# A change to a kernel

A Trainium2 kernel in raw Bass. Each change is traced through the code before it is run; then its result is given, and at the end why.

## The inputs

From the reference program:

~~~python
kernel_name = 'mk_xattn_ffn_d1_seqx_r4_665f51'
~~~

The reference program's inputs, by name, type and shape:

~~~text
x: float32 [16, 256, 256]
ctx_1024: float32 [16, 256, 256]
L0_xattn_Wq: float32 [256, 256]
L0_xattn_bq: float32 [256]
L0_xattn_Wk: float32 [256, 256]
L0_xattn_bk: float32 [256]
L0_xattn_Wv: float32 [256, 256]
L0_xattn_bv: float32 [256]
L0_ffn_Wg: float32 [256, 8]
L0_ffn_W1: float32 [8, 256, 1024]
L0_ffn_b1: float32 [8, 1024]
L0_ffn_W2: float32 [8, 1024, 256]
L0_ffn_b2: float32 [8, 256]
~~~

## The kernel

This version passes the check below. Parts that the changes do not touch are left out, as marked.

~~~python
import math
from contextlib import ExitStack
import numpy as np
import concourse.bass as bass
from concourse import mybir
F32 = mybir.dt.float32
F16 = mybir.dt.float16
BF16 = mybir.dt.bfloat16
I32 = mybir.dt.int32
ALU = mybir.AluOpType
ACT = mybir.ActivationFunctionType
AX = mybir.AxisListType
P = 128
def build(nc, x_d, ctx_d, wq_d, bq_d, wk_d, bk_d, wv_d, bv_d, wg_d, w1_d, b1_d, w2_d, b2_d, out_d):
    B, S, D = x_d.shape
    E, _, FF = w1_d.shape
    N = B * S
    K = max(N * 2 // E, 1)
    NT = N // P
    TP = 4
    NP = NT // TP
    PAIR = TP * P
    DC = D // P
    FC = FF // P
    KT = K // P
    SC = S // P
    EPS = 1e-5
    XS = 4.0
    AS = 16.0
    QS = XS * AS
    PS = 4096.0
    LIFT = PS * QS
    FS = 256.0
    SCORE = 1.0 / (XS * QS * math.sqrt(D))
    HI_ROUNDS, LO_ROUNDS = 8, 7
    LO_BITS = 2 * LO_ROUNDS
    STEP = [float(4 ** (HI_ROUNDS - 1 - r)) for r in range(HI_ROUNDS)] + [4.0 ** -(r + 1) for r in range(LO_ROUNDS)]
    ROUNDS = len(STEP)
    HOTS = 4
    KEEP = 5
    EARLY = 4
    ST_X1 = 4
    NOWHERE = float(N)
    LAST = B * S // P // 4 - 2
    with ExitStack() as stack:
        def sb(name, shape, dt=F32):
            return stack.enter_context(nc.sbuf_tensor(name, shape, dt))
        def sem(name):
            return stack.enter_context(nc.semaphore(name))
        rows_d = nc.dram_tensor("rows_d", [N, D + E], F32).ap()
# ... lines 51 to 74 left out
        m_w = [sb(f"m_w{i}", [P, DC, D], F16) for i in "hl"]
# ... lines 76 to 80 left out
        ctx = sb("ctx", [P, 2, TP, D])
        xn = sb("xn", [P, TP, D])
        xn2 = sb("xn2", [P, 2, TP, D])
        xrow = sb("xrow", [P, TP, 2, D], F16)
        st12 = sb("st12", [P, 2, 2, 6]); st1, st2 = st12[:, 0], st12[:, 1]; st2L = sb("st2L", [P, 2, 2, 6])
        rstd12 = sb("rstd12", [P, 2, TP]); rstd1, rstd2 = rstd12[:, 0], rstd12[:, 1]; nmr1 = sb("nmr1", [P, TP])
        rstd2L = sb("rstd2L", [P, 2, TP]); nmr2L = sb("nmr2L", [P, 2, TP])
        xT = [sb(f"xT{i}", [P, DC, PAIR], F16) for i in "hl"]
        cT = [sb(f"cT{i}", [P, DC, PAIR], F16) for i in "hl"]
        gT = [sb(f"gT{i}", [P, DC, PAIR], F16) for i in "hl"]
        v = [sb(f"v{i}", [P, 2, TP, D], F16) for i in "hl"]
        prob = sb("prob", [P, TP, S])
        pT = [sb(f"pT{i}", [P, SC, PAIR], F16) for i in "hl"]
# ... lines 94 to 97 left out
        HT = NT // 2
# ... lines 99 to 120 left out
        hi_e = sb("hi_e", [P, NT])
        oneh = sb("oneh", [P, NT, P], BF16)
        inhi = sb("inhi", [P, NT, KT])
        val = sb("val", [P, NT, 2, KT], BF16)
        idp = sb("idp", [P, 2, KT])
        ids = sb("ids", [P, KT], I32)
        ids_s = sb("ids_s", [P, KT], I32)
# ... lines 128 to 132 left out
        w1 = [sb(f"w1{i}", [P, DC, FF], F16) for i in "hl"]
        w2 = [sb(f"w2{i}", [P, FC, D], F16) for i in "hl"]
# ... lines 135 to 148 left out
        x2T = yo[:].rearrange("p t d -> p (t d)").bitcast(F16)[:, 0:4 * PAIR].rearrange("p (c k) -> p c k", c=4)
        bank = [stack.enter_context(nc.psum_tensor(f"bank{i}", [P, 2, 512], F32)) for i in range(4)]
        A_, B_, C_, D_ = bank
        rowT16 = [a.bitcast(F16)[:, 0:4 * P] for a in (C_[:, 0, :], C_[:, 1, :], D_[:, 1, :], C_[:, 0, :])]
        names = """ld_x0 ld_x1 ld_wqk ld_wv ld_wg ld_b ld_bv ld_b2 ld_c0 ld_c1 const0 const1 const2 const3 and_s same_s
            w_hi_s w_lo_s b_tr b_col wqk_tr wq_sum_s bq_s wq_off_s wqc_s wqc_hi wqc_lo wk_hi wk_lo
            m_mm m_hi m_lo u_mm ub_s wgc_s
            ln1_st var_s rstd_s ln1_mr ln1_nmr xn_rdy xbv wg_hi_s wg_lo_s
            x_tr x_hi x_lo c_tr c_hi c_lo g_mm g_hi g_lo v_mm v_hi v_lo
            s_mm s_max s_nb s_exp s_ri p_tr p_hi p_lo o_mm o_ev
            ln2_st late_st late_var late_rstd ln2_nmr xn2_pool xn2_rdy row_hi row_lo row_t st_x1 st_xn
            x2_tr x2_ev l_mm l_ev
            gate_r st_gate key_tr key_ev srch_c kint_s khi_s klo_s krel_s thr_s thr3_s srch_cmp srch_act srch_mm t12i_s tshl_s kth_s half_s
            kq_s kq_mm above_s tot_s pref_mm pos_a pos_s split_i early_s
# ... lines 163 to 167 left out
        def phase_a(body):
            for n in range(NP + 2):
                body(n, n)
        def runs(n, k, shift):
            return 0 <= k - shift < NP
        LD_X, LD_C = (s["ld_x0"], s["ld_x1"]), (s["ld_c0"], s["ld_c1"])
        def landed(n):
            return 16 * (n // 2 + 1)
        def half(a, h):
            return a[:, :, h * 2 * P:(h + 1) * 2 * P]
        def by_half(b, h):
            return b[:, h, :].rearrange("p (c k) -> p c k", c=2)
        def tiles(n):
            return bass.ds(n * TP, TP)
        @block.sync
        def _(sp):
# ... lines 184 to 189 left out
            for i in range(2):
                if i:
                    sp.wait_ge(LD_C[0], landed(0))
                sp.dma_start(ctx[:, i], cv[:, i * TP:(i + 1) * TP, :]).then_inc(LD_C[i], 16)
                sp.dma_start(xres[:, i * TP:(i + 1) * TP, :], xv[:, i * TP:(i + 1) * TP, :]).then_inc(LD_X[i], 16)
            sp.dma_start(bv_bc[:], bv_d.partition_broadcast(P)).then_inc(s["ld_bv"], 16)
            def body(n, k):
                if n + 2 < NP:
                    sp.wait_ge(s["c_tr"], n + 1)
                    sp.dma_start(ctx[:, n % 2], cv[:, tiles(n + 2), :]).then_inc(LD_C[n % 2], 16)
                    sp.wait_ge(s["ln1_st"], 2 * (n + 1))
                    sp.dma_start(xres[:, tiles(n + 2), :], xv[:, tiles(n + 2), :]).then_inc(LD_X[n % 2], 16)
                if k == 3:
                    sp.dma_start(w1r[:, :, :], w1_d[0].rearrange("(c p) f -> p c f", p=P)).then_inc(s["ld_w1"], 16)
                if k == NP - 2:
                    sp.dma_start(w2r[:, :, :], w2_d[0].rearrange("(c p) f -> p c f", p=P)).then_inc(s["ld_w2"], 16)
                if runs(n, k, 2):
                    sp.wait_ge(s["row_lo"], TP * (n - 1))
                    if n - 2 < LAST:
                        if n >= 3:
                            sp.wait_ge(s["l_mm"], n - 2)
                        for t in range(TP):
                            sp.dma_start_transpose(x2T[:, :, t * P:(t + 1) * P], xrow[:, t].rearrange("p a d -> p (a d)")).then_inc(s["row_t"], 16)
                    sp.dma_start(rv[:, tiles(n - 2), 0:D], xrow[:].rearrange("p t a d -> p t (a d)").bitcast(F32)).then_inc(s["st_xn"], 16)
            phase_a(body)
            sp.wait_ge(s["gate_r"], 1)
            sp.dma_start(rv[:, :, D:D + E], gate[:, :, :]).then_inc(s["st_gate"], 16)
            sp.wait_ge(s["o_ev"], TP * NP)
            for i in range(ST_X1):
                sp.dma_start(ov[:, i * NT // ST_X1:(i + 1) * NT // ST_X1, :], xres[:, i * NT // ST_X1:(i + 1) * NT // ST_X1, :]).then_inc(s["st_x1"], 16)
            for e in range(E):
                sp.dma_start(b2_bc[:, e, :], b2_d[e, :].partition_broadcast(P)).then_inc(s["ld_b2"], 16)
            def rows_T(e, first):
                for h, (gat, ext) in enumerate((("gat_a", "ext_a"), ("gat_b", "ext_b"))):
                    if first and h == 0:
                        continue
                    sp.wait_ge(s[gat], 8 * KT * (e + h))
                    if not first:
                        sp.wait_ge(s["h_mm"], 2 * FC * (e - 1) + FC * (h + 1))
                    for t in range(h * KT // 2, (h + 1) * KT // 2):
                        sp.dma_start_transpose(exT[:, :, t * P:(t + 1) * P], ex16[:, t, 0:2 * D]).then_inc(s[ext], 16)
            def next_w1(e):
                sp.wait_ge(s["w1_lo_s"], 4 * e)
                sp.dma_start(w1r[:, :, :], w1_d[e].rearrange("(c p) f -> p c f", p=P)).then_inc(s["ld_w1"], 16)
# ... lines 234 to 240 left out
                    next_w1(e + 1)
            sp.wait_ge(s["sc_done"], 16 * KT * E)
            sp.wait_ge(s["st_x1"], 16 * ST_X1)
            sp.wait_ge(s["st_xn"], 16 * NP)
            sp.wait_ge(s["st_gate"], 16)
        @block.gpsimd
        def _(pool):
# ... lines 248 to 268 left out
            def pairs_of(a, h=None):
                v4 = a[:].rearrange("p (a b) -> p a b", a=2)
                return v4 if h is None else v4[:, h:h + 1]
            def scales(i, first, second):
# ... lines 273 to 285 left out
                if first:
                    pool.tensor_tensor(pairs_of(nmr1), st1[:, :, 1:6:3], rstd1.rearrange("p (a b) -> p a b", a=2), ALU.mult).then_inc(s["ln1_mr"], 1)
                    pool.wait_ge(s["ln1_mr"], i + 1)
                    pool.tensor_scalar(nmr1[:], nmr1[:], -1.0, XS, ALU.mult, ALU.add).then_inc(s["ln1_nmr"], 1)
            def late_rstd(m):
                i = m - LAST
                pool.wait_ge(s["late_st"], 2 * (i + 1))
                pool.tensor_scalar(pairs_of(rstd2L[:, i]), st2L[:, i, :, 2:6:3], 1.0 / (D * XS * XS), EPS / (XS * XS), ALU.mult, ALU.add).then_inc(s["late_var"], 1)
                pool.wait_ge(s["late_var"], i + 1)
                pool.tensor_tensor(rstd2L[:, i], rstd2L[:, i], mhalf[:, 0], ALU.pow).then_inc(s["late_rstd"], 1)
            def add_bv(n):
                pool.wait_ge(s["xn_rdy"], TP * (n + 1))
                pool.tensor_tensor(xres[:, tiles(n), :], xres[:, tiles(n), :], bv_bc[:].unsqueeze(1).broadcast_to([P, TP, D]), ALU.add).then_inc(s["xbv"], 1)
            def split_rows(m, meanwhile=None):
                if m >= 1:
                    pool.wait_ge(s["st_xn"], 16 * m)
                    pool.wait_ge(s["row_t"], 16 * TP * min(m, LAST))
                if m < LAST:
                    pool.tensor_copy(xrow[:, :, 0, :], xn2[:, m % 2]).then_inc(s["row_hi"], TP)
                else:
                    for t in range(TP):
                        pool.tensor_copy(xrow[:, t, 0, :], xn2[:, m % 2, t]).then_inc(s["row_hi"], 1)
                if meanwhile:
                    meanwhile(m + 1)
                pool.wait_ge(s["row_hi"], TP * (m + 1))
                if m < LAST:
                    pool.tensor_tensor(xrow[:, :, 1, :], xn2[:, m % 2], xrow[:, :, 0, :], ALU.subtract).then_inc(s["row_lo"], TP)
                else:
                    for t in range(TP):
                        pool.tensor_tensor(xrow[:, t, 1, :], xn2[:, m % 2, t], xrow[:, t, 0, :], ALU.subtract).then_inc(s["row_lo"], 1)
            def normed_rows(m):
                for t in range(TP):
                    pool.tensor_scalar(xn2[:, m % 2, t], xres[:, m * TP + t], st2[:, t // 2, 1 + 3 * (t % 2):2 + 3 * (t % 2)], rstd2[:, t:t + 1],
                                       ALU.subtract, ALU.mult).then_inc(s["xn2_pool"], 1)
                pool.wait_ge(s["xn2_pool"], TP * (m + 1))
                split_rows(m)
            pool.wait_ge(s["const1"], 5)
# ... lines 323 to 336 left out
            def body(n, k):
                if 1 <= n < NP:
                    scales(n + 1, n + 1 < NP, n >= 2)
                if runs(n, k, 2) and n - 2 < LAST:
                    normed_rows(n - 2)
                if runs(n, k, -1):
                    add_bv(n + 1)
                if n == NP:
                    late_rstd(LAST)
                    pool.wait_ge(s["xn2_rdy"], TP)
                    split_rows(LAST, late_rstd)
                if n == NP + 1:
                    pool.wait_ge(s["xn2_rdy"], 2 * TP)
                    split_rows(LAST + 1)
            phase_a(body)
            rows_out = out_d.rearrange("b s d -> (b s) d")
            def gather(e, first, second=False):
                pool.wait_ge(s["ids_s_"], e + 1)
                if second:
                    pool.wait_ge(s["ex_tr"], KT // 2)
                    pool.wait_ge(s["ext_b"], 8 * KT)
                elif not first:
                    pool.wait_ge(s["ext_a"], 8 * KT * (e - 1))
                    pool.wait_ge(s["ext_b"], 8 * KT * e)
                if not first:
                    pool.wait_ge(s["ge_s"], e)
                    pool.wait_ge(s["tick_g"], e)
                pool.tensor_tensor(pool_tick[:, 0:1], eps[:, 0:1], eps[:, 0:1], ALU.add).then_inc(s["tick_g"], 1)
                for t in range(KT):
                    pool.indirect_dma_start(out=ex[:, t, :], out_offset=None, in_=rows_d,
                                            in_offset=bass.IndirectOffsetOnAxis(ap=ids[:, t:t + 1], axis=0)
                                            ).then_inc(s["gat_b" if t >= KT // 2 else f"gat_{t}" if first else "gat_a"], 16)
            def scatter(e, first):
                if not first:
                    pool.wait_ge(s["sc_done"], 16 * KT * e)
                for t in range(KT):
                    pool.wait_ge(s["y_o"], KT * e + t + 1)
                    if not first:
                        pool.wait_ge(s["tick_s"], KT * (e - 1) + t + 1)
                    pool.tensor_tensor(pool_tick[:, t + 1:t + 2], eps[:, 0:1], eps[:, 0:1], ALU.add).then_inc(s["tick_s"], 1)
                    pool.indirect_dma_start(out=rows_out, out_offset=bass.IndirectOffsetOnAxis(ap=ids_s[:, t:t + 1], axis=0),
                                            in_=yo[:, t, :], in_offset=None, compute_op=ALU.add).then_inc(s["sc_done"], 16)
            pool.wait_ge(s["st_xn"], 16 * NP)
            pool.wait_ge(s["st_gate"], 16)
            gather(0, True)
            pool.wait_ge(s["st_x1"], 16 * ST_X1)
            gather(1, False, True)
            scatter(0, True)
# ... lines 385 to 389 left out
        def _(act):
            def hi(dst, src, mm, done, count, scale=1.0, bias=0.0, func=ACT.Identity):
                act.wait_ge(s[mm], count)
                act.activation(dst, src, func, bias=bias, scale=scale).then_inc(s[done], 1)
            def apply_ln1(n):
                act.wait_ge(s["ln1_nmr"], n + 1)
                if n:
                    act.wait_ge(s["x_tr"], n)
                for t in range(TP):
                    act.activation(xn[:, t, :], xres[:, n * TP + t], ACT.Identity,
                                   bias=nmr1[:, t:t + 1], scale=rstd1[:, t:t + 1]).then_inc(s["xn_rdy"], 1)
            def apply_ln2(m):
                act.wait_ge(s["ln2_nmr"], m - LAST + 1)
                act.wait_ge(s["row_lo"], TP * (m - 1))
                for t in range(TP):
                    act.activation(xn2[:, m % 2, t], xres[:, m * TP + t], ACT.Identity,
                                   bias=nmr2L[:, m - LAST, t:t + 1], scale=rstd2L[:, m - LAST, t:t + 1]).then_inc(s["xn2_rdy"], 1)
            def x1_evict(m):
                for h in range(2):
                    act.wait_ge(s["x2_tr"], 2 * (m - LAST) + h + 1)
                    act.activation(half(x1T[m - LAST], h), by_half(C_, h), ACT.Copy).then_inc(s["x2_ev"], 1)
            def evict_v(n):
                if n < NP - 1:
                    act.wait_ge(s["v_mm"], n + 1)
                    act.activation(v[0][:, n % 2], D_[:].rearrange("p a (b d) -> p (a b) d", d=D), ACT.Identity).then_inc(s["v_hi"], 1)
                else:
                    for h in range(2):
                        act.wait_ge(s["v_mm"], n + 1 + h)
                        act.activation(v[0][:, n % 2, 2 * h:2 * h + 2], D_[:, h, :].rearrange("p (b d) -> p b d", d=D), ACT.Identity).then_inc(s["v_hi"], 1)
            def w1_hi(e, c):
                act.activation(w1[0][:, c], w1r[:, c], ACT.Copy, scale=FS).then_inc(s["w1_hi_s"], 1)
            act.dma_start(brow[NB1:NB1 + DC, :], bq_d.rearrange("(f p) -> f p", p=P)).then_inc(s["ld_b"], 16)
            act.dma_start(brow[NB1 + DC:NB1 + 2 * DC, :], bk_d.rearrange("(f p) -> f p", p=P)).then_inc(s["ld_b"], 16)
# ... lines 423 to 425 left out
            act.wait_ge(s["b_tr"], 1)
            act.activation(bcol[:], A_[:, 1, 0:NB1 + 2 * DC], ACT.Copy).then_inc(s["b_col"], 1)
            hi(wkT[0].rearrange("p c d -> p (c d)"), B_[:, 1, :], "wqk_tr", "wk_hi", 2, scale=AS)
            hi(wqcT[0], wqc, "wqc_s", "wqc_hi", DC)
            hi(w_hi[:], w_raw[:, 2], "ld_wv", "w_hi_s", 16, scale=AS)
            hi(cT[0][:], C_[:], "c_tr", "c_hi", 1, scale=XS)
            hi(m_w[0][:].rearrange("p c d -> p (c d)"), A_[:, 0, :], "m_mm", "m_hi", 1, scale=1.0 / AS)
            apply_ln1(0)
            evict_v(0)
            def body(n, k):
                if runs(n, k, 0):
                    hi(xT[0][:], C_[:], "x_tr", "x_hi", n + 1)
                    if k == 0:
                        act.wait_ge(s["ub_s"], 1)
                    for c in range(DC):
                        act.wait_ge(s["g_mm"], DC * n + c + 1)
                        act.activation(gT[0][:, c, :], A_[:, c, :], ACT.Identity, bias=ub[:, c:c + 1]).then_inc(s["g_hi"], 1)
                if k == 0:
                    act.wait_ge(s["ld_wg"], 16)
                    act.activation(wg16[:, :, 0:E], wg[:], ACT.Copy, scale=AS).then_inc(s["wg_hi_s"], 1)
                    act.wait_ge(s["const2"], 5)
                if n == NP - 1:
                    evict_v(n)
                if runs(n, k, 1):
                    for h in range(2):
                        hi(half(pT[0], h), by_half(B_, h), "p_tr", "p_hi", 2 * (n - 1) + h + 1, scale=PS / LIFT)
                if runs(n, k, -1):
                    apply_ln1(n + 1)
                if runs(n, k, 0) and 0 < n < NP - 1:
                    evict_v(n)
                if runs(n, k, -1):
                    hi(cT[0][:], B_[:], "c_tr", "c_hi", n + 2, scale=XS)
                if n in (NP - 3, NP - 2):
                    act.wait_ge(s["ld_w1"], 16)
                    w1_hi(0, n - (NP - 3))
                if k >= NP:
                    x1_evict(n - 2)
                    if n == NP:
                        act.activation(act_tick[:], eps[:, 0:1], ACT.Sigmoid)
                    apply_ln2(n - 2)
                if runs(n, k, 0):
                    if k != 0:
                        act.wait_ge(s["p_tr"], 2 * n)
                        act.wait_ge(s["s_ri"], n)
                    for h in range(2):
                        act.wait_ge(s["s_max"], 2 * n + h + 1)
                        act.activation(nbias[:, 2 * h:2 * h + 2], nmax[:, 2 * h:2 * h + 2], ACT.Identity, bias=lift[:], scale=SCORE).then_inc(s["s_nb"], 1)
                        act.wait_ge(s["s_nb"], 2 * n + h + 1)
                        for t in range(2 * h, 2 * h + 2):
                            act.activation(prob[:, t, :], D_[:, t // 2, (t % 2) * S:(t % 2 + 1) * S], ACT.Exp,
                                           bias=nbias[:, t:t + 1], scale=SCORE,
                                           accum_out=rsum[:, t:t + 1]).then_inc(s["s_exp"], 1)
# ... lines 478 to 540 left out
        def _(dve):
            def stats(n, st, a, h):
                dve.bn_stats(st[:, h, :], xres[:, n * TP + 2 * h:n * TP + 2 * h + 2, :].rearrange("p t d -> p d t")).then_inc(s[a + "_st"], 1)
            def lo(dst, src, hi_, ready, count, done, scale=None):
                dve.wait_ge(s[ready], count)
                if scale is None:
                    dve.tensor_tensor(dst, src, hi_, ALU.subtract).then_inc(s[done], 1)
                else:
                    dve.scalar_tensor_tensor(dst, src, scale, hi_, ALU.mult, ALU.subtract).then_inc(s[done], 1)
            def w1_lo(e, j):
                c, cols = j // 2, slice((j % 2) * (FF // 2), (j % 2 + 1) * (FF // 2))
                dve.wait_ge(s["w1_hi_s"], DC * e + c + 1)
                dve.scalar_tensor_tensor(w1[1][:, c, cols], w1r[:, c, cols], FS, w1[0][:, c, cols],
                                         ALU.mult, ALU.subtract).then_inc(s["w1_lo_s"], 1)
            def search_constants():
                dve.wait_ge(s["const2"], 1)
                dve.tensor_scalar(apart[:], apart[:], E - 1, None, ALU.bitwise_and).then_inc(s["and_s"], 1)
                dve.wait_ge(s["and_s"], 1)
                dve.tensor_scalar(same16[:], apart[:], 0.0, None, ALU.is_equal).then_inc(s["same_s"], 1)
                dve.wait_ge(s["same_s"], 1)
                dve.wait_ge(s["const1"], 6)
                dve.tensor_tensor(order16[:, 0], same16[:], before16[:], ALU.mult).then_inc(s["early_s"], 1)
                dve.tensor_copy(order16[:, 1:4], same16[:, :].unsqueeze(1).broadcast_to([P, 3, P])).then_inc(s["early_s"], 1)
                dve.tensor_scalar(half16[:], same16[:], -0.5, None, ALU.mult).then_inc(s["half_s"], 1)
            search_constants()
            dve.wait_ge(s["wqk_tr"], 1)
            dve.tensor_reduce(wq_sum[:], B_[:, 0, :].rearrange("p (c d) -> p c d", c=DC), AX.X, ALU.add).then_inc(s["wq_sum_s"], 1)
            dve.wait_ge(s["b_col"], 1)
            dve.tensor_scalar(bq256[:], bcol[:, NB1:NB1 + DC], 1.0 / D, None, ALU.mult).then_inc(s["bq_s"], 1)
# ... lines 570 to 573 left out
            for c in range(DC):
                dve.tensor_scalar(wqc[:, c, :], B_[:, 0, c * D:(c + 1) * D], wq_off[:, c:c + 1], AS, ALU.add, ALU.mult).then_inc(s["wqc_s"], 1)
            lo(wkT[1].rearrange("p c d -> p (c d)"), B_[:, 1, :], wkT[0].rearrange("p c d -> p (c d)"), "wk_hi", 1, "wk_lo", AS)
            dve.wait_ge(s["wqc_s"], DC)
            lo(wqcT[1], wqc, wqcT[0], "wqc_hi", 1, "wqc_lo")
            lo(w_lo[:], w_raw[:, 2], w_hi[:], "w_hi_s", 1, "w_lo_s", AS)
            dve.wait_ge(LD_X[0], landed(0))
            for h in range(2):
                stats(0, st1, "ln1", h)
            lo(cT[1][:], C_[:], cT[0][:], "c_hi", 1, "c_lo", XS)
            lo(m_w[1][:].rearrange("p c d -> p (c d)"), A_[:, 0, :], m_w[0][:].rearrange("p c d -> p (c d)"), "m_hi", 1, "m_lo", 1.0 / AS)
            def small_results():
                dve.wait_ge(s["u_mm"], 1)
                dve.tensor_scalar(ub[:], A_[:, 1, P:P + DC], XS, None, ALU.mult).then_inc(s["ub_s"], 1)
                dve.wait_ge(s["ub_s"], 1)
            def body(n, k):
                def next_stats():
                    dve.wait_ge(s["ln1_nmr"], n + 1)
                    dve.wait_ge(LD_X[(n + 1) % 2], landed(n + 1))
                    for h in range(2):
                        stats(n + 1, st1, "ln1", h)
                def low_v():
                    if n < NP - 1:
                        lo(v[1][:, n % 2], D_[:].rearrange("p a (b d) -> p (a b) d", d=D), v[0][:, n % 2], "v_hi", n + 1, "v_lo")
                    else:
                        for h in range(2):
                            lo(v[1][:, n % 2, 2 * h:2 * h + 2], D_[:, h, :].rearrange("p (b d) -> p b d", d=D),
                               v[0][:, n % 2, 2 * h:2 * h + 2], "v_hi", n + 1 + h, "v_lo")
                def x1_stats(h):
                    m = n - 1
                    if m < LAST:
                        if h == 0 and n >= 2:
                            dve.wait_ge(s["xn2_pool"], TP * (n - 1))
                        st, name = st2, "ln2_st"
                    else:
                        st, name = st2L[:, m - LAST], "late_st"
                    dve.wait_ge(s["o_ev"], TP * m + 2 * h + 2)
                    dve.bn_stats(st[:, h, :], xres[:, m * TP + 2 * h:m * TP + 2 * h + 2, :].rearrange("p t d -> p d t")).then_inc(s[name], 1)
                def late_scale(m):
                    i = m - LAST
                    dve.wait_ge(s["late_rstd"], i + 1)
                    r2, n2 = (a.rearrange("p (a b) -> p a b", a=2) for a in (rstd2L[:, i], nmr2L[:, i]))
                    dve.wait_ge(s["late_rstd"], i + 1)
                    dve.scalar_tensor_tensor(n2, st2L[:, i, :, 1:6:3], -1.0, r2, ALU.mult, ALU.mult).then_inc(s["ln2_nmr"], 1)
                def late_logit(m):
                    i = m - LAST
                    src = (D_[:, 1, 0:TP * E], B_[:, 0, 0:TP * E])[i]
                    dve.wait_ge(s["l_mm"], NP - i)
                    dve.scalar_tensor_tensor(logit[:, tiles(m), :], src.rearrange("p (t e) -> p t e", e=E), AS,
                                             rstd2L[:, i].unsqueeze(2).broadcast_to([P, TP, E]), ALU.mult, ALU.mult).then_inc(s["l_ev"], 1)
                def add_attended(t):
                    if t % 2 == 0:
                        dve.wait_ge(s["o_mm"], TP * (n - 1) + t + 2)
                    xt = xres[:, (n - 1) * TP + t]
                    dve.scalar_tensor_tensor(xt, A_[:, t // 2, (t % 2) * D:(t % 2 + 1) * D], rinv[:, t:t + 1], xt,
                                             ALU.mult, ALU.add).then_inc(s["o_ev"], 1)
                def row_max():
                    for h in range(2):
                        dve.wait_ge(s["s_mm"], 2 * n + h + 1)
                        if n:
                            dve.wait_ge(s["s_nb"], 2 * n)
                        dve.tensor_reduce(nmax[:, 2 * h:2 * h + 2], D_[:, h, :].rearrange("p (b k) -> p b k", k=S), AX.X, ALU.max, negate=True).then_inc(s["s_max"], 1)
                if runs(n, k, -1):
                    next_stats()
# ... lines 638 to 640 left out
                if runs(n, k, 0):
                    lo(xT[1][:], C_[:], xT[0][:], "x_hi", n + 1, "x_lo")
                    for c in range(DC):
                        dve.wait_ge(s["g_hi"], DC * n + c + 1)
                        dve.scalar_tensor_tensor(gT[1][:, c, :], A_[:, c, :], ub[:, c:c + 1], gT[0][:, c, :],
                                                 ALU.add, ALU.subtract).then_inc(s["g_lo"], 1)
                if n == NP - 1:
                    low_v()
                if runs(n, k, 1):
                    for h in range(2):
# ... lines 651 to 661 left out
                    dve.wait_ge(s["xbv"], n)
                    for t in range(TP):
                        add_attended(t)
                if runs(n, k, -1):
                    lo(cT[1][:], B_[:], cT[0][:], "c_hi", n + 2, "c_lo", XS)
                if n == NP:
                    for h in range(2):
                        x1_stats(h)
                if 0 <= n - 3 < LAST:
                    src = D_ if n == NP else C_
                    dve.wait_ge(s["l_mm"], n - 2)
                    dve.tensor_reduce(logit[:, tiles(n - 3), :], src[:, 0, 0:2 * TP * E].rearrange("p (t a e) -> p t e a", a=2, e=E),
                                      AX.X, ALU.add).then_inc(s["l_ev"], 1)
# ... lines 675 to 692 left out
            def w1_lo_piece(i):
                c, cols = i // 4, slice((i % 4) * (FF // 4), (i % 4 + 1) * (FF // 4))
                if i == 0:
                    dve.wait_ge(s["w1_hi_s"], DC)
                w = dve.scalar_tensor_tensor(w1[1][:, c, cols], w1r[:, c, cols], FS, w1[0][:, c, cols], ALU.mult, ALU.subtract)
                if i % 2:
                    w.then_inc(s["w1_lo_s"], 1)
# ... lines 700 to 773 left out
            def onehot(j):
                part = slice(NT // HOTS * j, NT // HOTS * (j + 1))
                dve.tensor_tensor(oneh[:, part].rearrange("p t (k o) -> p t k o", o=2),
                                  iota16[:].rearrange("p (k o) -> p k o", o=2).unsqueeze(1).broadcast_to([P, NT // HOTS, P // 2, 2]),
                                  lo_e[:, part].unsqueeze(2).broadcast_to([P, NT // HOTS, P // 2, 2]),
                                  ALU.is_equal).then_inc(s["hot_s"], 1)
            def read_list(e, first, from_=D_):
                dve.wait_ge(s["id_mm"], e + 1)
                if not first:
                    dve.wait_ge(s["ids_s_"], e)
                dve.tensor_copy(idp[:], from_[:, 0, 0:2 * KT].rearrange("p (a t) -> p a t", a=2)).then_inc(s["id_ev"], 1)
            def ids_of(e, first):
                dve.wait_ge(s["id_ev"], e + 1)
                if not first:
                    dve.wait_ge(s["idss_s"], e)
                dve.scalar_tensor_tensor(ids[:], idp[:, 0, :], float(P), idp[:, 1, :], ALU.mult, ALU.add).then_inc(s["ids_s_"], 1)
# ... lines 790 to 802 left out
            def b1_of(e, first):
                if not first:
                    dve.wait_ge(s["h_hi"], 2 * FC * e)
                dve.tensor_copy(b1e[:], bcol[:, bass.ds(e * FC, FC)]).then_inc(s["b1e_s"], 1)
# ... lines 807 to 870 left out
        def _(pe):
            def pairs(out, lhs, rhs, chunks):
                terms = [(a, b, c) for c in range(chunks) for a, b in ((0, 0), (0, 1), (1, 0))]
                for i, (a, b, c) in enumerate(terms):
                    last = pe.matmul(out, lhs(a, c), rhs(b, c), start=i == 0, stop=i == len(terms) - 1)
                return last
            def transposes(out, src, t0, t1):
                for t in range(t0, t1):
                    for c in range(DC):
                        last = pe.transpose(out[:, c, t * P:(t + 1) * P], src[:, t, c * P:(c + 1) * P], ident[:])
                return last
            def x_transposes(n):
                for h in range(2):
                    pe.wait_ge(s["xn_rdy"], TP * n + 2 * h + 2)
                    last = transposes(C_, xn, 2 * h, 2 * h + 2)
                last.then_inc(s["x_tr"], 1)
            def half_T(out, src, h):
                for t in range(2):
                    for c in range(2):
                        last = pe.transpose(out[:, h, (2 * c + t) * P:(2 * c + t + 1) * P],
                                            src[:, 2 * h + t, c * P:(c + 1) * P], ident[:])
                return last
            def keep_awake(out, moving, times):
                for _ in range(times):
                    pe.matmul(out, before16[:], moving, start=True, stop=True)
# ... lines 896 to 905 left out
            NR = NB1 + 2 * DC
# ... lines 907 to 917 left out
            def small_products():
                pe.wait_ge(s["b_col"], 1)
                for d in range(DC):
                    for e in range(DC):
                        last = pe.matmul(A_[:, 1, P + d:P + d + 1], wqc[:, e, d * P:(d + 1) * P], bcol[:, NB1 + DC + e:NB1 + DC + e + 1],
                                         start=e == 0, stop=e == DC - 1)
                last.then_inc(s["u_mm"], 1)
            def project_g(n):
                pe.wait_ge(s["c_lo"], n + 1)
                if n == 0:
                    pe.wait_ge(s["m_lo"], 1)
                    pe.wait_ge(s["ub_s"], 1)
                if n >= 2:
                    pe.wait_ge(s["o_ev"], TP * (n - 1))
                for e in range(DC):
                    pairs(A_[:, e, :], lambda a, d: m_w[a][:, d, e * P:(e + 1) * P],
                          lambda b, d: cT[b][:, d, :], DC).then_inc(s["g_mm"], 1)
            def transpose_p(n):
                for h in range(2):
                    pe.wait_ge(s["s_exp"], TP * (n - 1) + 2 * h + 2)
                    half_T(B_, prob, h).then_inc(s["p_tr"], 1)
            def project_v(n):
                if n == 0:
                    pe.wait_ge(s["w_lo_s"], 1)
                    pe.wait_ge(s["c_lo"], 1)
                for t in range(TP):
                    last = pairs(D_[:, t // 2, (t % 2) * D:(t % 2 + 1) * D], lambda a, d: cT[a][:, d, t * P:(t + 1) * P],
                                 lambda b, d: wsp[b][:, d, :], DC)
                    if t == TP - 1 or n == NP - 1 and t == 1:
                        last.then_inc(s["v_mm"], 1)
            def router(m):
                pe.wait_ge(s["row_t"], 16 * TP * (m + 1))
                pe.wait_ge(s["wg_lo_s"], 1)
                to = C_
                if m + 3 < NP:
                    pe.wait_ge(s["x_lo"], m + 4)
                else:
                    pe.wait_ge(s["s_exp"], TP * NP)
                    to = D_
                for t in range(TP):
                    for c in range(2 * DC):
                        last = pe.matmul(to[:, 0, t * 2 * E:(t + 1) * 2 * E], x2T[:, c, t * P:(t + 1) * P], wg16[:, c % DC, :],
                                         start=c == 0, stop=c == 2 * DC - 1)
                last.then_inc(s["l_mm"], 1)
            def attend(n):
                pe.wait_ge(s["v_lo"], n if n < NP else n + 1)
                if n < NP:
                    pe.wait_ge(s["g_lo"], DC * (n + 1))
                for t in range(TP):
                    if t % 2 == 0:
                        pe.wait_ge(s["p_lo"], 2 * (n - 1) + t // 2 + 1)
                    pairs(A_[:, t // 2, (t % 2) * D:(t % 2 + 1) * D], lambda a, c: pT[a][:, c, t * P:(t + 1) * P],
                          lambda b, c: v[b][:, (n - 1) % 2, (t // SC) * SC + c, :], SC).then_inc(s["o_mm"], 1)
            def transpose_ctx(n):
                pe.wait_ge(LD_C[(n + 1) % 2], landed(n + 1))
                if n:
                    pe.wait_ge(s["p_lo"], 2 * n)
                transposes(B_, ctx[:, (n + 1) % 2], 0, TP).then_inc(s["c_tr"], 1)
            def score(n):
                pe.wait_ge(s["g_lo"], DC * (n + 1))
                pe.wait_ge(s["x_lo"], n + 1)
                for t in range(TP):
                    if t == 0 or n == NP - 1 and t == 2:
                        pe.wait_ge(s["v_lo"], n + 1 + t // 2)
                    b0 = (t // SC) * S
                    last = pairs(D_[:, t // 2, (t % 2) * S:(t % 2 + 1) * S], lambda a, e: xT[a][:, e, t * P:(t + 1) * P],
                                 lambda b, e: gT[b][:, e, b0:b0 + S], DC)
                    if t % 2 == 1:
                        last.then_inc(s["s_mm"], 1)
            def transpose_x(n):
                if n >= 3:
                    pe.wait_ge(s["l_ev"], n - 2)
                x_transposes(n + 1)
            def x1_transposes(m):
                if m == LAST:
                    pe.wait_ge(s["l_ev"], LAST - 1)
                    pe.wait_ge(s["wgc_s"], 1)
                else:
                    pe.wait_ge(s["x2_ev"], 2)
                for h in range(2):
                    pe.wait_ge(s["o_ev"], TP * m + 2 * h + 2)
                    half_T(C_, xres[:, m * TP:(m + 1) * TP], h).then_inc(s["x2_tr"], 1)
            def router_sums():
                pe.wait_ge(s["ld_wg"], 16)
                pe.wait_ge(s["const1"], 6)
                for d in range(DC):
                    last = pe.matmul(C_[:, 1, 0:E], onesf[:], wg[:, d, :], start=d == 0, stop=d == DC - 1)
                last.then_inc(s["u_mm"], 1)
# ... lines 1006 to 1018 left out
            def body(n, k):
                if k == 0:
                    project_v(0)
                    small_products()
                    x_transposes(0)
                if runs(n, k, 0):
                    project_g(n)
                if runs(n, k, 1):
                    transpose_p(n)
                if runs(n, k, 0) and k != 0:
                    project_v(n)
                if n == NP:
                    x1_transposes(LAST)
                    late_router(LAST, 0)
                if n == NP - 1:
                    score(n)
                if runs(n, k, 1):
                    attend(n)
                if runs(n, k, -1):
                    transpose_ctx(n)
                if 0 <= n - 3 < LAST:
                    router(n - 3)
                if n == NP - 1:
                    router_sums()
                if runs(n, k, 0) and n < NP - 1:
                    score(n)
                if runs(n, k, -1):
                    transpose_x(n)
                if n == NP:
                    x1_transposes(LAST + 1)
                    late_router(LAST + 1, 0)
                    late_router(LAST + 1, 1)
                    late_router(LAST, 1)
# ... lines 1052 to 1081 left out
            def list_part(e, j):
                if j == 0:
                    pe.wait_ge(s["val_s"], 2 * (e + 1))
                pe.wait_ge(s["hot_s"], HOTS * e + j + 1)
                for t in range(NT // HOTS * j, NT // HOTS * (j + 1)):
                    last = pe.matmul(D_[:, 0, 0:2 * KT], oneh[:, t], val[:, t].rearrange("p a j -> p (a j)"),
                                     start=t == 0, stop=t == NT - 1)
                if j == HOTS - 1:
                    last.then_inc(s["id_mm"], 1)
            def list_of(e, first):
                if not first:
                    pe.wait_ge(s["id_ev"], e)
                for j in range(HOTS):
                    list_part(e, j)
            def row_transposes(t):
                pe.wait_ge(s[f"gat_{t}"], 16)
                if t == 3:
                    pe.wait_ge(s["ex0_act"], 1)
                for c in range(4):
                    last = pe.transpose(rowT16[t][:, c * P:(c + 1) * P], ex16[:, t, c * P:(c + 1) * P], ident16[:])
                last.then_inc(s["ex_tr"], 1)
            def early_unit(f, q):
                cols = slice(q * 256, (q + 1) * 256)
                return pairs(bank[f // 2][:, f % 2, cols], lambda a, c: w1[a][:, c, f * P:(f + 1) * P],
                             lambda b, c: exT[:, DC * b + c, cols], DC)
# ... lines 1107 to 1155 left out
INS = ["x", "ctx_1024", "L0_xattn_Wq", "L0_xattn_bq", "L0_xattn_Wk", "L0_xattn_bk", "L0_xattn_Wv", "L0_xattn_bv",
       "L0_ffn_Wg", "L0_ffn_W1", "L0_ffn_b1", "L0_ffn_W2", "L0_ffn_b2"]
def kernel(**inputs):
# ... lines 1159 to 1162 left out
    for name in INS:
        a = np.ascontiguousarray(inputs[name])
        arrays[f"in_{name}"] = a
        args.append(nc.dram_tensor(f"in_{name}", a.shape, mybir.dt.from_np(a.dtype), kind="ExternalInput").ap())
    out = nc.dram_tensor("out", inputs["x"].shape, F32, kind="ExternalOutput").ap()
# ... lines 1168 to 1171 left out
~~~

## The check

Each version is built for the chip and then run in the instruction-level simulator with its race detector on. The run must end, and the outputs must be finite and agree with the reference within bounds. A version can fail by a data race, a semaphore race, a deadlock, NaN or inf, wrong values, a read of memory that it has not written, or a refusal by the build. The simulator fills memory that was never written with NaN and refuses most reads of bytes that still belong to an earlier tile. The race detector takes semaphore waits and drains, with what follows from them, as order. Queue order serves between TensorE's matmuls and transposes, except in the row-tile case below; on another engine it does not order a compute instruction's write after an earlier compute instruction's read, whatever the distance. It also counts as data races, when nothing orders them, two engines on one PSUM bank and 32-partition quadrant, reads included; two matmuls from different row tiles of one tiling mode into one bank and quadrant; and two Pool instructions in which different Q7 cores both read or both write the same 16 partitions, the cores being counted from each operand's start partition. A wait on an engine's compute instruction covers its earlier compute instructions. Most reads of SBUF or PSUM bytes last written under another tensor's name are refused, padding included.

## Change 1, to the kernel above

~~~diff
--- before.py
+++ after.py
@@ -81,12 +81,12 @@
         ctx = sb("ctx", [P, 2, TP, D])
         xn = sb("xn", [P, TP, D])
         xn2 = sb("xn2", [P, 2, TP, D])
-        xrow = sb("xrow", [P, TP, 2, D], F16)
+        xrow = sb("xrow", [P, 2, TP, 2, D], F16)
         st12 = sb("st12", [P, 2, 2, 6]); st1, st2 = st12[:, 0], st12[:, 1]; st2L = sb("st2L", [P, 2, 2, 6])
         rstd12 = sb("rstd12", [P, 2, TP]); rstd1, rstd2 = rstd12[:, 0], rstd12[:, 1]; nmr1 = sb("nmr1", [P, TP])
         rstd2L = sb("rstd2L", [P, 2, TP]); nmr2L = sb("nmr2L", [P, 2, TP])
         xT = [sb(f"xT{i}", [P, DC, PAIR], F16) for i in "hl"]
-        cT = [sb(f"cT{i}", [P, DC, PAIR], F16) for i in "hl"]
+        cT0 = sb("cT0", [P, 2 * DC, PAIR], F16)
         gT = [sb(f"gT{i}", [P, DC, PAIR], F16) for i in "hl"]
         v = [sb(f"v{i}", [P, 2, TP, D], F16) for i in "hl"]
         prob = sb("prob", [P, TP, S])
@@ -121,6 +121,9 @@
         hi_e = sb("hi_e", [P, NT])
         oneh = sb("oneh", [P, NT, P], BF16)
         inhi = sb("inhi", [P, NT, KT])
+        spare = oneh[:].rearrange("p t k -> p (t k)").bitcast(F16)
+        crow = spare[:, 0:2 * TP * D].rearrange("p (t a d) -> p t a d", t=TP, a=2)
+        cT = [cT0, spare[:, 2 * TP * D:4 * TP * D].rearrange("p (c k) -> p c k", c=2 * DC)]
         val = sb("val", [P, NT, 2, KT], BF16)
         idp = sb("idp", [P, 2, KT])
         ids = sb("ids", [P, KT], I32)
@@ -154,9 +157,9 @@
             w_hi_s w_lo_s b_tr b_col wqk_tr wq_sum_s bq_s wq_off_s wqc_s wqc_hi wqc_lo wk_hi wk_lo
             m_mm m_hi m_lo u_mm ub_s wgc_s
             ln1_st var_s rstd_s ln1_mr ln1_nmr xn_rdy xbv wg_hi_s wg_lo_s
-            x_tr x_hi x_lo c_tr c_hi c_lo g_mm g_hi g_lo v_mm v_hi v_lo
+            x_tr x_hi x_lo c_tr c_hi c_lo c_t0 c_t1 g_mm g_hi g_lo v_mm v_hi v_lo
             s_mm s_max s_nb s_exp s_ri p_tr p_hi p_lo o_mm o_ev
-            ln2_st late_st late_var late_rstd ln2_nmr xn2_pool xn2_rdy row_hi row_lo row_t st_x1 st_xn
+            ln2_st late_st late_var late_rstd ln2_nmr xn2_pool xn2_rdy row_hi row_lo row_t st_x1 st_xn0 st_xn1
             x2_tr x2_ev l_mm l_ev
             gate_r st_gate key_tr key_ev srch_c kint_s khi_s klo_s krel_s thr_s thr3_s srch_cmp srch_act srch_mm t12i_s tshl_s kth_s half_s
             kq_s kq_mm above_s tot_s pref_mm pos_a pos_s split_i early_s
@@ -170,6 +173,8 @@
                 body(n, n)
         def runs(n, k, shift):
             return 0 <= k - shift < NP
+        ST_XN = s["st_xn0"], s["st_xn1"]
+        C_T = s["c_t0"], s["c_t1"]
         LD_X, LD_C = (s["ld_x0"], s["ld_x1"]), (s["ld_c0"], s["ld_c1"])
         def landed(n):
             return 16 * (n // 2 + 1)
@@ -193,9 +198,18 @@
                 sp.dma_start(ctx[:, i], cv[:, i * TP:(i + 1) * TP, :]).then_inc(LD_C[i], 16)
                 sp.dma_start(xres[:, i * TP:(i + 1) * TP, :], xv[:, i * TP:(i + 1) * TP, :]).then_inc(LD_X[i], 16)
             sp.dma_start(bv_bc[:], bv_d.partition_broadcast(P)).then_inc(s["ld_bv"], 16)
+            def context_T(m):
+                sp.wait_ge(s["c_lo"], m + 1)
+                if m >= 2:
+                    sp.wait_ge(s["v_mm"], m - 1)
+                for t in range(TP):
+                    sp.dma_start_transpose(cT[m % 2][:, :, t * P:(t + 1) * P], crow[:, t].rearrange("p a d -> p (a d)")).then_inc(C_T[m % 2], 16)
             def body(n, k):
                 if n + 2 < NP:
-                    sp.wait_ge(s["c_tr"], n + 1)
+                    if n:
+                        sp.wait_ge(s["c_lo"], n + 1)
+                    else:
+                        sp.wait_ge(s["c_tr"], 1)
                     sp.dma_start(ctx[:, n % 2], cv[:, tiles(n + 2), :]).then_inc(LD_C[n % 2], 16)
                     sp.wait_ge(s["ln1_st"], 2 * (n + 1))
                     sp.dma_start(xres[:, tiles(n + 2), :], xv[:, tiles(n + 2), :]).then_inc(LD_X[n % 2], 16)
@@ -205,12 +219,16 @@
                     sp.dma_start(w2r[:, :, :], w2_d[0].rearrange("(c p) f -> p c f", p=P)).then_inc(s["ld_w2"], 16)
                 if runs(n, k, 2):
                     sp.wait_ge(s["row_lo"], TP * (n - 1))
+                    rows = xrow[:, n % 2]
                     if n - 2 < LAST:
                         if n >= 3:
                             sp.wait_ge(s["l_mm"], n - 2)
                         for t in range(TP):
-                            sp.dma_start_transpose(x2T[:, :, t * P:(t + 1) * P], xrow[:, t].rearrange("p a d -> p (a d)")).then_inc(s["row_t"], 16)
-                    sp.dma_start(rv[:, tiles(n - 2), 0:D], xrow[:].rearrange("p t a d -> p t (a d)").bitcast(F32)).then_inc(s["st_xn"], 16)
+                            sp.dma_start_transpose(x2T[:, :, t * P:(t + 1) * P], rows[:, t].rearrange("p a d -> p (a d)")).then_inc(s["row_t"], 16)
+                    sp.dma_start(rv[:, tiles(n - 2), 0:D], rows.rearrange("p t a d -> p t (a d)").bitcast(F32)).then_inc(ST_XN[n % 2], 16)
+                if n + 2 < NP:
+                    context_T(n + 2)
+            context_T(1)
             phase_a(body)
             sp.wait_ge(s["gate_r"], 1)
             sp.dma_start(rv[:, :, D:D + E], gate[:, :, :]).then_inc(s["st_gate"], 16)
@@ -241,7 +259,8 @@
                     next_w1(e + 1)
             sp.wait_ge(s["sc_done"], 16 * KT * E)
             sp.wait_ge(s["st_x1"], 16 * ST_X1)
-            sp.wait_ge(s["st_xn"], 16 * NP)
+            for i in range(2):
+                sp.wait_ge(ST_XN[i], 16 * NP // 2)
             sp.wait_ge(s["st_gate"], 16)
         @block.gpsimd
         def _(pool):
@@ -297,22 +316,23 @@
                 pool.wait_ge(s["xn_rdy"], TP * (n + 1))
                 pool.tensor_tensor(xres[:, tiles(n), :], xres[:, tiles(n), :], bv_bc[:].unsqueeze(1).broadcast_to([P, TP, D]), ALU.add).then_inc(s["xbv"], 1)
             def split_rows(m, meanwhile=None):
-                if m >= 1:
-                    pool.wait_ge(s["st_xn"], 16 * m)
-                    pool.wait_ge(s["row_t"], 16 * TP * min(m, LAST))
+                if m >= 2:
+                    pool.wait_ge(ST_XN[m % 2], 16 * (m // 2))
+                    pool.wait_ge(s["l_mm"], min(m - 1, LAST))
+                rows = xrow[:, m % 2]
                 if m < LAST:
-                    pool.tensor_copy(xrow[:, :, 0, :], xn2[:, m % 2]).then_inc(s["row_hi"], TP)
+                    pool.tensor_copy(rows[:, :, 0, :], xn2[:, m % 2]).then_inc(s["row_hi"], TP)
                 else:
                     for t in range(TP):
-                        pool.tensor_copy(xrow[:, t, 0, :], xn2[:, m % 2, t]).then_inc(s["row_hi"], 1)
+                        pool.tensor_copy(rows[:, t, 0, :], xn2[:, m % 2, t]).then_inc(s["row_hi"], 1)
                 if meanwhile:
                     meanwhile(m + 1)
                 pool.wait_ge(s["row_hi"], TP * (m + 1))
                 if m < LAST:
-                    pool.tensor_tensor(xrow[:, :, 1, :], xn2[:, m % 2], xrow[:, :, 0, :], ALU.subtract).then_inc(s["row_lo"], TP)
+                    pool.tensor_tensor(rows[:, :, 1, :], xn2[:, m % 2], rows[:, :, 0, :], ALU.subtract).then_inc(s["row_lo"], TP)
                 else:
                     for t in range(TP):
-                        pool.tensor_tensor(xrow[:, t, 1, :], xn2[:, m % 2, t], xrow[:, t, 0, :], ALU.subtract).then_inc(s["row_lo"], 1)
+                        pool.tensor_tensor(rows[:, t, 1, :], xn2[:, m % 2, t], rows[:, t, 0, :], ALU.subtract).then_inc(s["row_lo"], 1)
             def normed_rows(m):
                 for t in range(TP):
                     pool.tensor_scalar(xn2[:, m % 2, t], xres[:, m * TP + t], st2[:, t // 2, 1 + 3 * (t % 2):2 + 3 * (t % 2)], rstd2[:, t:t + 1],
@@ -376,7 +396,8 @@
                     pool.tensor_tensor(pool_tick[:, t + 1:t + 2], eps[:, 0:1], eps[:, 0:1], ALU.add).then_inc(s["tick_s"], 1)
                     pool.indirect_dma_start(out=rows_out, out_offset=bass.IndirectOffsetOnAxis(ap=ids_s[:, t:t + 1], axis=0),
                                             in_=yo[:, t, :], in_offset=None, compute_op=ALU.add).then_inc(s["sc_done"], 16)
-            pool.wait_ge(s["st_xn"], 16 * NP)
+            for i in range(2):
+                pool.wait_ge(ST_XN[i], 16 * NP // 2)
             pool.wait_ge(s["st_gate"], 16)
             gather(0, True)
             pool.wait_ge(s["st_x1"], 16 * ST_X1)
@@ -416,6 +437,11 @@
                     for h in range(2):
                         act.wait_ge(s["v_mm"], n + 1 + h)
                         act.activation(v[0][:, n % 2, 2 * h:2 * h + 2], D_[:, h, :].rearrange("p (b d) -> p b d", d=D), ACT.Identity).then_inc(s["v_hi"], 1)
+            def split_context(m):
+                act.wait_ge(LD_C[m % 2], landed(m))
+                if m >= 2:
+                    act.wait_ge(C_T[(m - 1) % 2], 16 * TP * ((m - 1) // 2 + (m - 1) % 2))
+                act.activation(crow[:, :, 0, :], ctx[:, m % 2], ACT.Copy, scale=XS).then_inc(s["c_hi"], 1)
             def w1_hi(e, c):
                 act.activation(w1[0][:, c], w1r[:, c], ACT.Copy, scale=FS).then_inc(s["w1_hi_s"], 1)
             act.dma_start(brow[NB1:NB1 + DC, :], bq_d.rearrange("(f p) -> f p", p=P)).then_inc(s["ld_b"], 16)
@@ -428,7 +454,7 @@
             hi(wkT[0].rearrange("p c d -> p (c d)"), B_[:, 1, :], "wqk_tr", "wk_hi", 2, scale=AS)
             hi(wqcT[0], wqc, "wqc_s", "wqc_hi", DC)
             hi(w_hi[:], w_raw[:, 2], "ld_wv", "w_hi_s", 16, scale=AS)
-            hi(cT[0][:], C_[:], "c_tr", "c_hi", 1, scale=XS)
+            hi(cT0[:, 0:DC], C_[:], "c_tr", "c_hi", 1, scale=XS)
             hi(m_w[0][:].rearrange("p c d -> p (c d)"), A_[:, 0, :], "m_mm", "m_hi", 1, scale=1.0 / AS)
             apply_ln1(0)
             evict_v(0)
@@ -441,6 +467,7 @@
                         act.wait_ge(s["g_mm"], DC * n + c + 1)
                         act.activation(gT[0][:, c, :], A_[:, c, :], ACT.Identity, bias=ub[:, c:c + 1]).then_inc(s["g_hi"], 1)
                 if k == 0:
+                    split_context(1)
                     act.wait_ge(s["ld_wg"], 16)
                     act.activation(wg16[:, :, 0:E], wg[:], ACT.Copy, scale=AS).then_inc(s["wg_hi_s"], 1)
                     act.wait_ge(s["const2"], 5)
@@ -453,8 +480,8 @@
                     apply_ln1(n + 1)
                 if runs(n, k, 0) and 0 < n < NP - 1:
                     evict_v(n)
-                if runs(n, k, -1):
-                    hi(cT[0][:], B_[:], "c_tr", "c_hi", n + 2, scale=XS)
+                if n + 2 < NP:
+                    split_context(n + 2)
                 if n in (NP - 3, NP - 2):
                     act.wait_ge(s["ld_w1"], 16)
                     w1_hi(0, n - (NP - 3))
@@ -580,7 +607,7 @@
             dve.wait_ge(LD_X[0], landed(0))
             for h in range(2):
                 stats(0, st1, "ln1", h)
-            lo(cT[1][:], C_[:], cT[0][:], "c_hi", 1, "c_lo", XS)
+            lo(cT0[:, DC:], C_[:], cT0[:, 0:DC], "c_hi", 1, "c_lo", XS)
             lo(m_w[1][:].rearrange("p c d -> p (c d)"), A_[:, 0, :], m_w[0][:].rearrange("p c d -> p (c d)"), "m_hi", 1, "m_lo", 1.0 / AS)
             def small_results():
                 dve.wait_ge(s["u_mm"], 1)
@@ -644,6 +671,8 @@
                         dve.wait_ge(s["g_hi"], DC * n + c + 1)
                         dve.scalar_tensor_tensor(gT[1][:, c, :], A_[:, c, :], ub[:, c:c + 1], gT[0][:, c, :],
                                                  ALU.add, ALU.subtract).then_inc(s["g_lo"], 1)
+                if k == 0:
+                    lo(crow[:, :, 1, :], ctx[:, 1], crow[:, :, 0, :], "c_hi", 2, "c_lo", XS)
                 if n == NP - 1:
                     low_v()
                 if runs(n, k, 1):
@@ -662,8 +691,8 @@
                     dve.wait_ge(s["xbv"], n)
                     for t in range(TP):
                         add_attended(t)
-                if runs(n, k, -1):
-                    lo(cT[1][:], B_[:], cT[0][:], "c_hi", n + 2, "c_lo", XS)
+                if n + 2 < NP:
+                    lo(crow[:, :, 1, :], ctx[:, n % 2], crow[:, :, 0, :], "c_hi", n + 3, "c_lo", XS)
                 if n == NP:
                     for h in range(2):
                         x1_stats(h)
@@ -923,15 +952,17 @@
                                          start=e == 0, stop=e == DC - 1)
                 last.then_inc(s["u_mm"], 1)
             def project_g(n):
-                pe.wait_ge(s["c_lo"], n + 1)
-                if n == 0:
+                if n:
+                    pe.wait_ge(C_T[n % 2], 16 * TP * (n // 2 + n % 2))
+                else:
+                    pe.wait_ge(s["c_lo"], 1)
                     pe.wait_ge(s["m_lo"], 1)
                     pe.wait_ge(s["ub_s"], 1)
                 if n >= 2:
                     pe.wait_ge(s["o_ev"], TP * (n - 1))
                 for e in range(DC):
                     pairs(A_[:, e, :], lambda a, d: m_w[a][:, d, e * P:(e + 1) * P],
-                          lambda b, d: cT[b][:, d, :], DC).then_inc(s["g_mm"], 1)
+                          lambda b, d: cT[n % 2][:, DC * b + d, :], DC).then_inc(s["g_mm"], 1)
             def transpose_p(n):
                 for h in range(2):
                     pe.wait_ge(s["s_exp"], TP * (n - 1) + 2 * h + 2)
@@ -941,7 +972,7 @@
                     pe.wait_ge(s["w_lo_s"], 1)
                     pe.wait_ge(s["c_lo"], 1)
                 for t in range(TP):
-                    last = pairs(D_[:, t // 2, (t % 2) * D:(t % 2 + 1) * D], lambda a, d: cT[a][:, d, t * P:(t + 1) * P],
+                    last = pairs(D_[:, t // 2, (t % 2) * D:(t % 2 + 1) * D], lambda a, d: cT[n % 2][:, DC * a + d, t * P:(t + 1) * P],
                                  lambda b, d: wsp[b][:, d, :], DC)
                     if t == TP - 1 or n == NP - 1 and t == 1:
                         last.then_inc(s["v_mm"], 1)
@@ -968,11 +999,6 @@
                         pe.wait_ge(s["p_lo"], 2 * (n - 1) + t // 2 + 1)
                     pairs(A_[:, t // 2, (t % 2) * D:(t % 2 + 1) * D], lambda a, c: pT[a][:, c, t * P:(t + 1) * P],
                           lambda b, c: v[b][:, (n - 1) % 2, (t // SC) * SC + c, :], SC).then_inc(s["o_mm"], 1)
-            def transpose_ctx(n):
-                pe.wait_ge(LD_C[(n + 1) % 2], landed(n + 1))
-                if n:
-                    pe.wait_ge(s["p_lo"], 2 * n)
-                transposes(B_, ctx[:, (n + 1) % 2], 0, TP).then_inc(s["c_tr"], 1)
             def score(n):
                 pe.wait_ge(s["g_lo"], DC * (n + 1))
                 pe.wait_ge(s["x_lo"], n + 1)
@@ -1034,8 +1060,6 @@
                     score(n)
                 if runs(n, k, 1):
                     attend(n)
-                if runs(n, k, -1):
-                    transpose_ctx(n)
                 if 0 <= n - 3 < LAST:
                     router(n - 3)
                 if n == NP - 1:
~~~

### Trace

1. The hunks in order.
- `xrow` becomes `[P, 2, TP, 2, D]`. `cT0` `[P, 2*DC, PAIR]` replaces the two `cT` tensors.
- `spare`, `crow` and `cT[1]` are views of `oneh`.
- Semaphores `c_t0`, `c_t1`, `st_xn0`, `st_xn1` are named and `st_xn` goes. The tuples `ST_XN` and `C_T` are formed.
- SP gains `context_T(m)`, a changed ctx reload wait, `xrow[:, n % 2]` and split store semaphores.
- The final waits on the stores are split in two, on SP and Pool.
- `split_rows` has new reuse waits.
- ACT gains `split_context`. The first eviction goes to `cT0`, and later ones leave `B_`.
- DVE does the low half into `cT0` and then `crow`.
- PE: `project_g` and `project_v` index `cT[n % 2]`, and `transpose_ctx` goes.

2. Sizes. `x2T` has four chunks and `DC` two, so D=256. `early_unit` covers 512 columns of `exT` and `rowT16` has four entries, so KT=8 and N=512E. ACT waits on `ld_w1` at n=NP-3 while SP issues that load at k==3. The listed input `L0_ffn_Wg` is [256, 8], so E is 8. NP=8, NT=32, LAST=6 follow and are used below. `oneh` then has 32*128=4096 elements. `crow` takes 0..2047 and `cT[1]` takes 2048..4095, exactly filling it. Does a view overflow? No: 4*TP*D=4096.

3. Growth. `cT` was 2*2*512*2=4096 bytes and `cT0` is 4*512*2=4096. `xrow` grows from 4096 to 8192. Net is 4 KiB per partition. The total cannot be formed from the printed lines.

4. Layout. `crow[:, t]` flattened is 512 columns, a*256+d. The transpose delivers chunk j=2a+c at `cT[...][:, j, t*P:...]`. The readers use `DC * b + d` and `DC * a + d`, which match. For tile 0, `cT0[:, 0:DC]` holds high and `cT0[:, DC:]` holds low, the same order. Dtype is 2-byte, the destination is SBUF, the issuer is SP; these are among the Trainium skill's DMA transpose conditions. All printed transposes are on the SP queue, so no second transposing stream is introduced.

5. `C_T` counts; each `context_T` adds 64. m=1 gives c_t1=64, m=2 c_t0=64, m=3 c_t1=128, m=7 c_t1=256. `project_g(1)` waits 64*(0+1)=64, n=2 waits 64, n=3 waits 128, n=7 waits 64*(3+1)=256. Could `context_T(3)` help meet the wait of `project_g(1)`? It waits `v_mm` >= 2, which `project_v(1)` raises after that wait. ACT's `split_context(2)` waits c_t1 >= 64, and m=3 transposes need c_lo=4, behind `split_context(3)`. Each wait has one set of increments.

6. Overwrite of `cT[m % 2]`. `context_T(m)` waits `v_mm` >= m-1, so `project_v(m-2)` is done. In trips n>=1 `project_g` precedes `project_v`. At k=0 the order is reversed: `v_mm`=1 comes before `project_g(0)` reads `cT0`. Is `context_T(2)` then early? It also waits c_lo >= 3. That DVE instruction lies behind `g_hi` >= 2, which ACT raises after `g_mm` >= 2, the end of `project_g(0)`. The extra chain closes it.

7. `crow` reuse. `split_context(2)` waits c_t1 >= 64 before writing the high half. DVE's low half waits `c_hi` >= 3, so it inherits that order. m=7: `split_context(7)` at n=5 waits c_t0 >= 64*3=192, from m=2, 4, 6. DVE's reads of the previous high half are behind c_lo, which `context_T` awaited. No overlap remains.

8. `ctx` slots. SP at n=0 waits `c_tr` >= 1, the PE reader of tile 0. At n=1 it waits `c_lo` >= 2, the low half of tile 1, which itself waited for `c_hi`. At n=5 it waits 6 and loads tile 7. DVE reads `ctx[:, n % 2]` for tile n+2, the same slot parity. `LD_C` gets its next 16 only after the reader of the former value has gone on.

9. Deadlock at the start. `context_T(1)` sits before all of SP's loop and needs c_lo=2. That needs ACT's `split_context(1)` and DVE's k==0 line, both after gT of tile 0. Tiles 0 and 1 of x and ctx are issued earlier. SP then loads ctx tile 2, which `split_context(2)` needs, and DVE's `c_hi` >= 3 follows. Nothing printed there asks for a later SP load.

10. Middle trip n=4. SP waits c_lo>=5 (DVE trip 2) and ln1_st>=10 (trip 3), and loads tile 6. It waits row_lo>=12 from Pool `normed_rows(2)`, whose waits are st_xn0>=16 and l_mm>=1 (PE trip 3). Then comes l_mm>=2 from `router(1)` in PE trip 4, which needs x_lo>=5 and row_t>=128 (SP trip 3). `context_T(6)` waits c_lo>=7 and v_mm>=5. DVE's c_hi>=7 needs ctx tile 6, loaded at the head of SP's trip, and c_t1>=192 from `context_T(5)`, issued in trip 3. No cycle. In the last trips, `split_rows(7)` needs l_mm>=6 from `router(5)` in PE trip 8, which needs s_exp>=32 and row_t>=384 (SP trip 7). The left-out `late_router` is not guessed at.

11. `xrow` reuse. m=2 waits st_xn0>=16, the store of m=0; m=3 waits st_xn1>=16; m=7 waits 48. Transposes of m-2 are covered by l_mm>=m-1, since `router(m-2)` waited for row_t. At m=7, min(6,6)=6 covers m=5. Totals are four stores each, 64 = `16 * NP // 2`. For `row_t`, transposes of m wait l_mm>=m, so `router(m-1)` has already passed.

12. Lost Pool waits. Formerly `st_xn` in `split_rows(m-1)` showed that the low-half read of `xn2` for m-2 had ended. Does `normed_rows(m)` now overwrite `xn2[:, m % 2]` unordered? `split_rows(m-1)` still waits `row_hi` >= TP*m, a later Pool instruction than that read, and such a wait covers earlier ones. ACT's `apply_ln2` keeps its `row_lo` wait. It holds.

13. Lost PE waits. `transpose_ctx` carried `p_lo` >= 2n and `LD_C`. `transpose_p(n+1)` writes `B_` after `attend(n)`, which waits p_lo up to 2n. Its first use follows `m_lo`, behind DVE's `B_` reads of the weights, and ACT's read of `B_` is behind `wk_hi`, which DVE awaited. `project_g(1)` writes `A_` after `score(0)` waited `g_lo` >= 2; from n=2 it waits `o_ev`. `project_v(n)` writes `D_` behind `transpose_p`'s s_exp>=4n.

14. Later writing of `oneh`. `onehot` writes it in the routing phase, after the c_t counts reached PE and `project_v(7)` reached DVE through `v_mm` and `v_hi`. All bytes of `crow` and `cT[1]` are written under `oneh` before being read. The left-out lines show no other early user that can be traced.

15. Weighing. The riskiest new access is the transpose into `cT0` for tile 2, since `v_mm` alone does not cover `project_g(0)`; `c_lo` >= 3 closes it. Remaining doubt lies in the 4 KiB of space and in unseen lines. The forecast is a pass.

Verdict before the run: it passes the check (chance of passing: 83 in 100).

### Result

The version passed the check. It also gave the right result on a Trainium2 chip.

## Why change 1 passed

A near version failed with a semaphore race:

~~~text
SemaphoreRace: Pool (I-544) waits for semaphore $179 st_xn >= 64, which can be met by SP (I-146) (incremented it to 64) and also by SP (I-160) (incremented it to 80): on hardware the wait may pass after either.
~~~

From that version to this one:

~~~diff
--- before.py
+++ after.py
@@ -160,5 +160,5 @@
             x_tr x_hi x_lo c_tr c_hi c_lo c_t0 c_t1 g_mm g_hi g_lo v_mm v_hi v_lo
             s_mm s_max s_nb s_exp s_ri p_tr p_hi p_lo o_mm o_ev
-            ln2_st late_st late_var late_rstd ln2_nmr xn2_pool xn2_rdy row_hi row_lo row_t st_x1 st_xn
+            ln2_st late_st late_var late_rstd ln2_nmr xn2_pool xn2_rdy row_hi row_lo row_t st_x1 st_xn0 st_xn1
             x2_tr x2_ev l_mm l_ev
             gate_r st_gate key_tr key_ev srch_c kint_s khi_s klo_s krel_s thr_s thr3_s srch_cmp srch_act srch_mm t12i_s tshl_s kth_s half_s
@@ -174,4 +174,5 @@
         def runs(n, k, shift):
             return 0 <= k - shift < NP
+        ST_XN = s["st_xn0"], s["st_xn1"]
         C_T = s["c_t0"], s["c_t1"]
         LD_X, LD_C = (s["ld_x0"], s["ld_x1"]), (s["ld_c0"], s["ld_c1"])
@@ -225,5 +226,5 @@
                         for t in range(TP):
                             sp.dma_start_transpose(x2T[:, :, t * P:(t + 1) * P], rows[:, t].rearrange("p a d -> p (a d)")).then_inc(s["row_t"], 16)
-                    sp.dma_start(rv[:, tiles(n - 2), 0:D], rows.rearrange("p t a d -> p t (a d)").bitcast(F32)).then_inc(s["st_xn"], 16)
+                    sp.dma_start(rv[:, tiles(n - 2), 0:D], rows.rearrange("p t a d -> p t (a d)").bitcast(F32)).then_inc(ST_XN[n % 2], 16)
                 if n + 2 < NP:
                     context_T(n + 2)
@@ -259,5 +260,6 @@
             sp.wait_ge(s["sc_done"], 16 * KT * E)
             sp.wait_ge(s["st_x1"], 16 * ST_X1)
-            sp.wait_ge(s["st_xn"], 16 * NP)
+            for i in range(2):
+                sp.wait_ge(ST_XN[i], 16 * NP // 2)
             sp.wait_ge(s["st_gate"], 16)
         @block.gpsimd
@@ -316,6 +318,6 @@
             def split_rows(m, meanwhile=None):
                 if m >= 2:
-                    pool.wait_ge(s["st_xn"], 16 * (m - 1))
-                    pool.wait_ge(s["row_t"], 16 * TP * min(m - 1, LAST))
+                    pool.wait_ge(ST_XN[m % 2], 16 * (m // 2))
+                    pool.wait_ge(s["l_mm"], min(m - 1, LAST))
                 rows = xrow[:, m % 2]
                 if m < LAST:
@@ -395,5 +397,6 @@
                     pool.indirect_dma_start(out=rows_out, out_offset=bass.IndirectOffsetOnAxis(ap=ids_s[:, t:t + 1], axis=0),
                                             in_=yo[:, t, :], in_offset=None, compute_op=ALU.add).then_inc(s["sc_done"], 16)
-            pool.wait_ge(s["st_xn"], 16 * NP)
+            for i in range(2):
+                pool.wait_ge(ST_XN[i], 16 * NP // 2)
             pool.wait_ge(s["st_gate"], 16)
             gather(0, True)
~~~

The place most easily broken is Pool's reuse of an `xrow` half while SP stores the other half. With two halves, the store of m-1 may be in flight when `split_rows(m)` asks for the store of m-2.

The near version counted both stores on one semaphore. At m=5 its `pool.wait_ge(s["st_xn"], 16 * (m - 1))` asks for 64, and the message names SP increments to 64 and to 80 as both able to meet it. The Trainium skill's DMA page gives the rule: two DMAs in flight sharing one semaphore can fill each other's count.

Here `.then_inc(ST_XN[n % 2], 16)` gives each half its own count, and m=5 waits `st_xn1` >= 32. The next store on that semaphore is m=5's own. SP issues it only after `row_lo` >= 24, which `split_rows(5)` raises after the wait, so it cannot help.

The message does not name the near version's `row_t` wait, and the printed lines do not give it the same flaw. `router(m-2)` raises `l_mm` to m-1 only after its own wait for `row_t` >= `16 * TP * (m - 1)`, and SP issues the transposes of m-1 only after `l_mm` >= m-1, so they cannot help meet that wait. `pool.wait_ge(s["l_mm"], min(m - 1, LAST))` replaces it and covers the same transposes through the router's wait. In the kernel before the change, one `xrow` and a wait for `16 * m` left no later store in flight.

The trace in hindsight. The forecast was right. Step 11 decided it: it counts the split store semaphores (16, 16, 48, total 64) and ties `l_mm` to the `row_t` wait. It tests reuse of the halves, but never asks whether the other half's store or the next store on the same parity could help meet a Pool wait; step 5 asks that for `C_T`, and the last sentence of step 11 settles it for `row_t`. Step 10 left `late_router` open and step 14 rested partly on left-out lines. The pass settles the 4 KiB of space and the unseen users of `oneh` for the simulator, and the given chip run had the right result.

To carry over. When a buffer written or drained by DMA goes from one slot to two and the reuse wait is loosened by one trip, check that every later DMA on the same semaphore is ordered after that wait or after the increments that the wait counts. One semaphore per slot, with the slot's next DMA issued only behind the waiter, closes it.
